# Filler matmuls on TensorE in the FFN slots of the chunked recurrence

A Trainium2 kernel in raw Bass, reviewed for correctness before it was run.

## The reference

~~~python
import numpy as np
import jax
import jax.numpy as jnp
def _softmax(x, axis=-1):
    return jax.nn.softmax(x, axis=axis)
def _gelu(x):
    return jax.nn.gelu(x, approximate=True)
def _silu(x):
    return jax.nn.silu(x)
def _sigmoid(x):
    return jax.nn.sigmoid(x)
def _layernorm(x, axis=-1, eps=1e-05):
    m = jnp.mean(x, axis=axis, keepdims=True)
    v = jnp.var(x, axis=axis, keepdims=True)
    return (x - m) / jnp.sqrt(v + eps)
def _scatter_add(tgt, idx, src, axis=0):
    return tgt.at[idx].add(src)
def _segment_sum(src, seg, n):
    return jax.ops.segment_sum(src, seg, n)
kernel_name = 'mk_adaln_ffn_d1_seqx_r8_8eb6b4'
def setup_inputs(seed: int=0):
    np.random.seed(seed)
    _w = jnp.asarray
    def _rec_inputs():
        import jax
        import jax.numpy as jnp
        _rk = jax.random.key(seed)
        x = -0.0003929 + 0.9999 * jax.random.normal(jax.random.fold_in(_rk, 1), (2, 512, 128), jnp.float32)
        _lenS = 512 - jax.random.randint(jax.random.fold_in(_rk, 7), (2,), 0, max(1, 512 // 4) + 1, jnp.int32)
        _lenS2 = 512 - jax.random.randint(jax.random.fold_in(_rk, 8), (2,), 0, max(1, 512 // 4) + 1, jnp.int32)
        cond_1024 = 0.00513981 + 1.0024 * jax.random.normal(jax.random.fold_in(_rk, 11), (2, 128), jnp.float32)
        return (x, cond_1024)
    x, cond_1024 = _rec_inputs()
    def _L0_cond_setup():
        import jax, jax.numpy as jnp
        import numpy as np
        key = jax.random.key(seed)
        k1, k2, k3, k4 = jax.random.split(key, 4)
        B, L, D = (32, 64, 128)
        scale = 1.0 / np.sqrt(D)
        return {'x': jax.random.normal(k1, (B, L, D), dtype=jnp.float32), 'h0': jax.random.normal(k2, (B, D), dtype=jnp.float32), 'Wx': jax.random.normal(k3, (D, D), dtype=jnp.float32) * scale, 'Wh': jax.random.normal(k4, (D, D), dtype=jnp.float32) * scale}
    _L0_cond_all = _L0_cond_setup()
    _L0_cond_in = {k: v for k, v in _L0_cond_all.items() if k in ('Wx', 'Wh')}
    del _L0_cond_all
    def _L0_ffn_setup():
        import jax, jax.numpy as jnp
        import numpy as np
        DIM = 128
        NUM_EXPERTS = 8
        EXPERT_DIM = 384
        B, S = (1, 256)
        key = jax.random.key(seed)
        ks = jax.random.split(key, 7)
        sd = 0.02
        x = jax.random.normal(ks[0], (B, S, DIM), dtype=jnp.float32)
        Wr = jax.random.normal(ks[1], (DIM, NUM_EXPERTS), dtype=jnp.float32) * sd
        br = jnp.zeros((NUM_EXPERTS,), dtype=jnp.float32)
        W1 = jax.random.normal(ks[2], (NUM_EXPERTS, DIM, EXPERT_DIM), dtype=jnp.float32) * sd
        b1 = jnp.zeros((NUM_EXPERTS, EXPERT_DIM), dtype=jnp.float32)
        W2 = jax.random.normal(ks[3], (NUM_EXPERTS, EXPERT_DIM, DIM), dtype=jnp.float32) * sd
        b2 = jnp.zeros((NUM_EXPERTS, DIM), dtype=jnp.float32)
        return {'x': x, 'Wr': Wr, 'br': br, 'W1': W1, 'b1': b1, 'W2': W2, 'b2': b2}
    _L0_ffn_all = _L0_ffn_setup()
    _L0_ffn_in = {k: v for k, v in _L0_ffn_all.items() if k in ('Wr', 'br', 'W1', 'b1', 'W2', 'b2')}
    del _L0_ffn_all
    return {'x': x, 'cond_1024': cond_1024, 'L0_cond_Wx': _L0_cond_in['Wx'], 'L0_cond_Wh': _L0_cond_in['Wh'], 'L0_ffn_Wr': _L0_ffn_in['Wr'], 'L0_ffn_br': _L0_ffn_in['br'], 'L0_ffn_W1': _L0_ffn_in['W1'], 'L0_ffn_b1': _L0_ffn_in['b1'], 'L0_ffn_W2': _L0_ffn_in['W2'], 'L0_ffn_b2': _L0_ffn_in['b2']}
def reference(x, cond_1024, L0_cond_Wx, L0_cond_Wh, L0_ffn_Wr, L0_ffn_br, L0_ffn_W1, L0_ffn_b1, L0_ffn_W2, L0_ffn_b2):
    import jax
    import jax.numpy as jnp
    def _L0_cond_ref(x, h0, Wx, Wh):
        import jax, jax.numpy as jnp
        import numpy as np
        xp = jnp.einsum('bld,de->ble', x, Wx)
        def step(h, xt):
            h_new = jnp.tanh(xt + h @ Wh)
            return (h_new, h_new)
        _, hs = jax.lax.scan(step, h0, jnp.swapaxes(xp, 0, 1))
        return jnp.swapaxes(hs, 0, 1)
    def _L0_ffn_ref(x, Wr, br, W1, b1, W2, b2):
        import jax, jax.numpy as jnp
        import numpy as np
        DIM = 128
        NUM_EXPERTS = 8
        EXPERT_DIM = 384
        B, S = (1, 256)
        router_logits = x @ Wr + br
        expert_idx = jnp.argmax(router_logits, axis=-1)
        onehot = jax.nn.one_hot(expert_idx, NUM_EXPERTS, dtype=x.dtype)
        h = jax.nn.gelu(jnp.einsum('bsd,edh->bseh', x, W1) + b1, approximate=False)
        y = jnp.einsum('bseh,ehd->bsed', h, W2) + b2
        out = jnp.einsum('bsed,bse->bsd', y, onehot)
        return out
    x = x + _L0_ffn_ref(_L0_cond_ref(x, cond_1024, L0_cond_Wx, L0_cond_Wh), L0_ffn_Wr, L0_ffn_br, L0_ffn_W1, L0_ffn_b1, L0_ffn_W2, L0_ffn_b2)
    return x
_drawn_inputs = setup_inputs
def setup_inputs(seed=0):
    import zlib
    import numpy as np
    out = dict(_drawn_inputs(seed))
    spreads = {'L0_ffn_br': (0.0, 0.1), 'L0_ffn_b1': (0.0, 0.399), 'L0_ffn_b2': (0.0, 0.1)}
    factors = {'cond_1024': 8.0}
    for name, (base, spread) in spreads.items():
        noise = np.random.default_rng([zlib.crc32(name.encode()), seed]).standard_normal(out[name].shape)
        drawn = base * np.exp(spread * noise) if base else spread * noise
        out[name] = jnp.asarray(drawn.astype(out[name].dtype))
    for name, factor in factors.items():
        out[name] = (out[name] * factor).astype(out[name].dtype)
    return out
~~~

## The kernel before

This version passed the check below.

~~~python
import concourse.bass as bass
from concourse import mybir
from concourse.alu_op_type import AluOpType as ALU
from contextlib import ExitStack
F32 = mybir.dt.float32
BF16 = mybir.dt.bfloat16
F16 = mybir.dt.float16
ACT = mybir.ActivationFunctionType
B, T, D = 2, 512, 128
E, H = 8, 384
KB = H // 128
C = 32
N = B * C
NCH = T // C
UP = 2.0 ** 10
S_MASK = 2
S_HM = S_MASK + 2
S_MM = S_HM + 3
ROOM = 8
MM1 = KB * E + KB
MM2 = KB * E + 1
def passes_before(n):
    return 4 * n - 3 * min(n // (E + 1), KB)
def slot_of(n):
    return S_MM + passes_before(n) // ROOM
S_GELU = [slot_of((k + 1) * (E + 1) - 1) + 1 for k in range(KB)]
S_TURN, S_STORE = 1, 2
S_XT, S_XP = 3, (4, 5)
S_XT0, S_XP0 = C - 6, (C - 4, C - 3)
S_W1 = 6
B_STEPS = [S_W1 + 5 + 3 * i for i in range(6)]
assert S_W1 + 3 * E < C
assert slot_of(MM1 + MM2 - 1) < C
assert S_GELU[KB - 1] + 2 < slot_of(MM1 + (KB - 1) * E)
def build(nc, x, cond, Wx, Wh, Wr, br, W1, b1, W2, b2, out):
    ctx = ExitStack()
    with ctx:
        def sb(name, shape, dt=F32):
            return ctx.enter_context(nc.sbuf_tensor(name, shape, dt))
        def ps(name, shape, dt=F32):
            return ctx.enter_context(nc.psum_tensor(name, shape, dt))
        def sem(name):
            return ctx.enter_context(nc.semaphore(name))
        x_sb = sb("x_sb", [N, NCH, D])
        cond_sb = sb("cond_sb", [B, D])
        Wx_sb = sb("Wx_sb", [D, D])
        Wh_sb = sb("Wh_sb", [D, D])
        Wr_sb = sb("Wr_sb", [D, E])
        br_sb = sb("br_sb", [N, E])
        W1_sb = sb("W1_sb", [D, E, H])
        W2_sb = sb("W2_sb", [128, E, KB, D])
        b_sb = sb("b_sb", [128, H + D])
        Wh_up = sb("Wh_up", [D, D])
        Wh_rest = sb("Wh_rest", [D, D])
        Wh_part = sb("Wh_part", [D, 3, D], BF16)
        Wh_16 = sb("Wh_16", [D, D], F16)
        Wr_up = sb("Wr_up", [D, E])
        Wr_rest = sb("Wr_rest", [D, E])
        Wr_part = sb("Wr_part", [D, 3, E], BF16)
        Wr_16 = sb("Wr_16", [D, E], F16)
        br_up = sb("br_up", [N, E])
        W1_rest = sb("W1_rest", [D, E, H])
        W1_part = sb("W1_part", [D, 3, E, H], BF16)
        W1_16 = sb("W1_16", [D, E, H], F16)
        W2_rest = sb("W2_rest", [128, E, KB, D])
        W2_part = sb("W2_part", [128, 3, E, KB, D], BF16)
        W2_16 = sb("W2_16", [128, E, KB, D], F16)
        b_rest = sb("b_rest", [128, H + D])
        b_part = sb("b_part", [128, H + D], BF16)
        ident = sb("ident", [128, 128])
        ident16 = sb("ident16", [128, 128], BF16)
        desc = sb("desc", [N, E])
        x_stage = sb("x_stage", [N, 2, D])
        xT = sb("xT", [D, 2, N])
        h0_up = sb("h0_up", [D, B])
        hi = sb("hi", [D, 2, B, C], F16)
        lo = sb("lo", [D, 2, B, C], F16)
        extreme = sb("extreme", [128, 1 + KB])
        logit = sb("logit", [N, E])
        top = sb("top", [N, 1])
        cand = sb("cand", [N, E])
        first = sb("first", [N, 1])
        onehot = sb("onehot", [128, 4, 32], BF16)
        onehotT = sb("onehotT", [128, N], BF16)
        mask_up = sb("mask_up", [128, E, N], F16)
        mask_one = sb("mask_one", [128, E, N], F16)
        hm_hi = sb("hm_hi", [D, E, N], F16)
        hm_lo = sb("hm_lo", [D, E, N], F16)
        g = sb("g", [128, KB, N])
        g_hi = sb("g_hi", [128, KB, N], F16)
        g_lo = sb("g_lo", [128, KB, N], F16)
        gm_hi = sb("gm_hi", [128, KB, E, N], F16)
        gm_lo = sb("gm_lo", [128, KB, E, N], F16)
        yT = sb("yT", [D, N])
        y_sb = sb("y_sb", [N, 2, D])
        pre = ps("pre", [128, 2, 512])
        state = ps("state", [128, 256, B])
        mask = ps("mask", [128, E, N])
        z = ps("z", [128, 2, 512])
        y = ps("y", [128, 4, 128])
        small = ps("small", [128, 4, 128])
        x0_loaded = sem("x0_loaded")
        x_loaded = sem("x_loaded")
        cond_loaded = sem("cond_loaded")
        wx_loaded = sem("wx_loaded")
        wh_loaded = sem("wh_loaded")
        wr_loaded = sem("wr_loaded")
        w1_loaded = sem("w1_loaded")
        w2_loaded = sem("w2_loaded")
        w2_first_loaded = sem("w2_first_loaded")
        b_loaded = sem("b_loaded")
        ident_zeroed = sem("ident_zeroed")
        ident_ready = sem("ident_ready")
        ident16_ready = sem("ident16_ready")
        desc_ready = sem("desc_ready")
        pads_zeroed = sem("pads_zeroed")
        x_staged = sem("x_staged")
        xT_made = sem("xT_made")
        xT_ready = sem("xT_ready")
        projected = sem("projected")
        h0_made = sem("h0_made")
        h0_ready = sem("h0_ready")
        wh_up_ready = sem("wh_up_ready")
        wh_split = sem("wh_split")
        wh_16_ready = sem("wh_16_ready")
        wr_split = sem("wr_split")
        b_split = sem("b_split")
        w1_cast = sem("w1_cast")
        w1_rest = sem("w1_rest")
        w2_cast = sem("w2_cast")
        w2_split = sem("w2_split")
        summed = sem("summed")
        h_ready = sem("h_ready")
        lo_ready = sem("lo_ready")
        logits_made = sem("logits_made")
        route_step = sem("route_step")
        onehot_ready = sem("onehot_ready")
        onehotT_made = sem("onehotT_made")
        onehotT_ready = sem("onehotT_ready")
        mask_made = sem("mask_made")
        mask_up_ready = sem("mask_up_ready")
        mask_one_ready = sem("mask_one_ready")
        hm_ready = sem("hm_ready")
        z_made = sem("z_made")
        g_ready = sem("g_ready")
        g_lo_ready = sem("g_lo_ready")
        gm_ready = sem("gm_ready")
        y_made = sem("y_made")
        yT_ready = sem("yT_ready")
        y_turned = sem("y_turned")
        y_ready = sem("y_ready")
        stored = [sem(f"stored_{q}") for q in range(2)]
        block = ctx.enter_context(nc.Block())
        def columns(buf, q, s):
            if buf is pre:
                return pre[:, q, s:s + C + 1:C]
            return buf[:, q, :, s]
        def before(q, s):
            return (q, s - 1) if s else (1 - q, C - 1)
        @block.sync
        def _(sp):
            sp.dma_start(x_sb[0:C, 0, :], x[0, 0:C, :]).then_inc(x0_loaded, 16)
            sp.dma_start(Wx_sb[:, :], Wx).then_inc(wx_loaded, 16)
            sp.wait_ge(pads_zeroed, 2)
            sp.dma_start(W1_sb[:, :, :], W1.rearrange("e d h -> d e h")).then_inc(w1_loaded, 16)
            for i in range(3):
                sp.dma_start(b_sb[32 * i:32 * i + E, 0:H], b1).then_inc(b_loaded, 16)
                sp.dma_start(b_sb[32 * i:32 * i + E, H:H + D], b2).then_inc(b_loaded, 16)
            for b in range(B):
                sp.dma_start(x_sb[b * C:(b + 1) * C, 1:NCH, :],
                             x[b, C:T, :].rearrange("(c s) d -> s c d", s=C)).then_inc(x_loaded, 16)
            sp.dma_start(W2_sb[:, :, :, :].rearrange("p e k d -> p (e k) d"),
                         W2.rearrange("e (k p) d -> p (e k) d", p=128)).then_inc(w2_loaded, 16)
            def store(c, q):
                sp.wait_ge(y_ready, c + 1)
                for b in range(B):
                    sp.dma_start(out[b, bass.ds(c * C, C), :],
                                 y_sb[b * C:(b + 1) * C, q, :]).then_inc(stored[q], 16)
            with sp.Fori(0, NCH // 2) as pair:
                for q in range(2):
                    store(2 * pair + q, q)
            for q in range(2):
                sp.wait_ge(stored[q], 16 * B * (NCH // 2))
        @block.gpsimd
        def _(pool):
            def stage_x(c, q):
                pool.wait_ge(xT_made, c - 1)
                nc.gpsimd.tensor_copy(x_stage[:, q, :], x_sb[:, c, :]).then_inc(x_staged, 1)
            def split_w2(k):
                w, rest = W2_sb[:, :, k, :], W2_rest[:, :, k, :]
                nc.gpsimd.tensor_tensor(rest, w, W2_part[:, 0, :, k, :], ALU.subtract).then_inc(w2_split, 1)
                pool.wait_ge(w2_split, 3 * k + 1)
                nc.gpsimd.tensor_copy(W2_part[:, 1, :, k, :], rest).then_inc(w2_split, 1)
                pool.wait_ge(w2_split, 3 * k + 2)
                nc.gpsimd.tensor_tensor(W2_part[:, 2, :, k, :], rest, W2_part[:, 1, :, k, :], ALU.subtract)\
                  .then_inc(w2_split, 1)
            pool.dma_start(cond_sb[:, :], cond).then_inc(cond_loaded, 16)
            nc.gpsimd.memset(ident[:, :], 0.0).then_inc(ident_zeroed, 1)
            nc.gpsimd.memset(b_sb[:, :], 0.0).then_inc(pads_zeroed, 1)
            nc.gpsimd.memset(onehot[:, :, :], 0.0).then_inc(pads_zeroed, 1)
            pool.wait_ge(ident_zeroed, 1)
            nc.gpsimd.affine_select(out=ident[:, :], in_=ident[:, :], compare_op=ALU.not_equal, fill=1.0,
                                    base=0, pattern=[[-1, 128]], channel_multiplier=1).then_inc(ident_ready, 1)
            for e in range(E):
                last = nc.gpsimd.memset(desc[:, e:e + 1], float(E - e))
            last.then_inc(desc_ready, 1)
            pool.dma_start(Wr_sb[:, :], Wr).then_inc(wr_loaded, 16)
            pool.dma_start(br_sb[:, :], br.rearrange("(o e) -> o e", o=1).to_broadcast([N, E])).then_inc(wr_loaded, 16)
            pool.dma_start(W2_part[:, 0, :, :, :].rearrange("p e k d -> p (e k) d"),
                           W2.rearrange("e (k p) d -> p (e k) d", p=128)).then_inc(w2_first_loaded, 16)
            pool.wait_ge(wr_loaded, 32)
            nc.gpsimd.tensor_scalar(Wr_up[:, :], Wr_sb[:, :], UP, None, ALU.mult).then_inc(wr_split, 1)
            nc.gpsimd.tensor_scalar(br_up[:, :], br_sb[:, :], UP, None, ALU.mult).then_inc(wr_split, 1)
            nc.gpsimd.tensor_copy(Wr_16[:, :], Wr_sb[:, :]).then_inc(wr_split, 1)
            pool.wait_ge(wr_split, 3)
            nc.gpsimd.tensor_copy(Wr_part[:, 0, :], Wr_up[:, :]).then_inc(wr_split, 1)
            pool.wait_ge(wr_split, 4)
            nc.gpsimd.tensor_tensor(Wr_rest[:, :], Wr_up[:, :], Wr_part[:, 0, :], ALU.subtract).then_inc(wr_split, 1)
            pool.wait_ge(wr_split, 5)
            nc.gpsimd.tensor_copy(Wr_part[:, 1, :], Wr_rest[:, :]).then_inc(wr_split, 1)
            pool.wait_ge(wr_split, 6)
            nc.gpsimd.tensor_tensor(Wr_part[:, 2, :], Wr_rest[:, :], Wr_part[:, 1, :], ALU.subtract)\
              .then_inc(wr_split, 1)
            pool.wait_ge(x_loaded, 16 * B)
            nc.gpsimd.tensor_copy(x_stage[:, 1, :], x_sb[:, 1, :]).then_inc(x_staged, 1)
            pool.wait_ge(w2_loaded, 16)
            pool.wait_ge(w2_first_loaded, 16)
            split_w2(0)
            stage_x(2, 0)
            split_w2(1)
            stage_x(3, 1)
            split_w2(2)
            with pool.Fori(2, NCH // 2) as pair:
                for q in range(2):
                    stage_x(2 * pair + q, q)
        @block.scalar
        def _(act):
            def step(t, q, s):
                act.wait_ge(summed, t + 1)
                nc.scalar.activation(columns(hi, q, s), columns(pre, q, s), ACT.Tanh, scale=1 / UP)
                nc.scalar.activation(state[:, 0, :], columns(pre, q, s), ACT.Tanh, scale=1 / UP).then_inc(h_ready, 1)
            def ffn_slot(c, s):
                if s == S_MASK + 1:
                    act.wait_ge(mask_made, c + 1)
                    nc.scalar.mul(mask_up[:, :, :], mask[:, :, :], UP).then_inc(mask_up_ready, 1)
                for k in range(KB):
                    if s == S_GELU[k]:
                        act.wait_ge(z_made, KB * c + k + 1)
                        nc.scalar.activation(g_hi[:, k, :], z[:, k % 2, 0:N], ACT.Gelu, scale=1 / UP)
                        nc.scalar.activation(g[:, k, :], z[:, k % 2, 0:N], ACT.Gelu, scale=1 / UP)\
                          .then_inc(g_ready, 1)
            def take_y(c):
                act.wait_ge(y_made, c + 1)
                nc.scalar.mul(yT[:, :], y[:, 0, 0:N], 1 / UP).then_inc(yT_ready, 1)
            def cast_w1(e, i):
                if i == 0:
                    nc.scalar.copy(W1_part[:, 0, e, :], W1_sb[:, e, :]).then_inc(w1_cast, 1)
                elif i == 1:
                    nc.scalar.copy(W1_16[:, e, :], W1_sb[:, e, :]).then_inc(w1_cast, 1)
                else:
                    act.wait_ge(w1_rest, 2 * e + 1)
                    nc.scalar.copy(W1_part[:, 1, e, :], W1_rest[:, e, :]).then_inc(w1_cast, 1)
            def cast_w2(k, experts):
                nc.scalar.copy(W2_16[:, experts, k, :], W2_sb[:, experts, k, :]).then_inc(w2_cast, 1)
            act.dma_start(x_sb[C:2 * C, 0, :], x[1, 0:C, :]).then_inc(x0_loaded, 16)
            act.dma_start(Wh_sb[:, :], Wh).then_inc(wh_loaded, 16)
            act.wait_ge(ident_ready, 1)
            nc.scalar.activation(yT[:, 0:1], ident[:, 0:1], ACT.Gelu)
            act.wait_ge(wh_loaded, 16)
            nc.scalar.copy(Wh_16[:, :], Wh_sb[:, :]).then_inc(wh_16_ready, 1)
            def chunk(c, q, residual=True):
                for s in range(C):
                    step(c * C + s, q, s)
                    if s == 0 and residual:
                        take_y(c - 2)
                    ffn_slot(c - 1, s)
            for s in range(C):
                step(s, 0, s)
                e, i = divmod(s - S_W1, 3)
                if 0 <= e < E:
                    if e == 0 and i == 0:
                        act.wait_ge(w1_loaded, 16)
                    cast_w1(e, i)
            for s in range(C):
                step(C + s, 1, s)
                ffn_slot(0, s)
                k, half = divmod(s - S_HM, 2)
                if 0 <= k < KB:
                    if k == 0 and half == 0:
                        act.wait_ge(w2_loaded, 16)
                    cast_w2(k, slice(half * E // 2, (half + 1) * E // 2))
            with act.Fori(1, NCH // 2) as pair:
                for q in range(2):
                    chunk(2 * pair + q, q)
            for s in range(C):
                if s == 0:
                    take_y(NCH - 2)
                ffn_slot(NCH - 1, s)
            take_y(NCH - 1)
        @block.vector
        def _(dve):
            def low_part(out, v, v_hi, by_product):
                return nc.vector.tensor_tensor_reduce(out=out, in0=v, in1=v_hi, scale=UP, scalar=0.0,
                                                      op0=ALU.subtract, op1=ALU.max, accum_out=extreme[:, by_product:by_product + 1])
            def split_state(t, q, s):
                dve.wait_ge(h_ready, t + 1)
                low_part(columns(lo, q, s), state[:, 0, :], columns(hi, q, s), 0).then_inc(lo_ready, 1)
            def ffn_slot(c, q, s):
                chunk_hi = hi[:, q:q + 1, :, :].rearrange("p o b s -> p o (b s)").to_broadcast([D, E, N])
                chunk_lo = lo[:, q:q + 1, :, :].rearrange("p o b s -> p o (b s)").to_broadcast([D, E, N])
                if s == 0:
                    dve.wait_ge(logits_made, c + 1)
                    nc.vector.tensor_tensor_reduce(out=logit[:, :], in0=small[0:N, 0, 0:E], in1=br_up[:, :],
                                                   scale=1.0, scalar=-3.0e38, op0=ALU.add, op1=ALU.max,
                                                   accum_out=top[:, :]).then_inc(route_step, 1)
                    dve.wait_ge(route_step, 3 * c + 1)
                    nc.vector.scalar_tensor_tensor(cand[:, :], logit[:, :], top[:, 0:1], desc[:, :],
                                                   ALU.is_equal, ALU.mult).then_inc(route_step, 1)
                    dve.wait_ge(route_step, 3 * c + 2)
                    nc.vector.tensor_reduce(first[:, :], cand[:, :], mybir.AxisListType.X, ALU.max)\
                      .then_inc(route_step, 1)
                elif s == 1:
                    dve.wait_ge(route_step, 3 * c + 3)
                    nc.vector.tensor_scalar(onehot[0:N, 0:3, 0:E],
                                            cand[:, :].rearrange("p (o e) -> p o e", o=1).to_broadcast([N, 3, E]),
                                            first[:, 0:1], None, ALU.is_equal).then_inc(onehot_ready, 1)
                if s == S_HM:
                    dve.wait_ge(mask_up_ready, c + 1)
                    nc.vector.tensor_tensor(hm_hi[:, :, :], mask_up[:, :, :], chunk_hi, ALU.mult).then_inc(hm_ready, 1)
                    nc.vector.tensor_scalar(mask_one[:, :, :], mask_up[:, :, :], 1 / UP, None, ALU.mult)\
                      .then_inc(mask_one_ready, 1)
                elif s == S_HM + 1:
                    dve.wait_ge(mask_one_ready, c + 1)
                    nc.vector.tensor_tensor(hm_lo[:, :, :], mask_one[:, :, :], chunk_lo, ALU.mult).then_inc(hm_ready, 1)
                elif s == S_HM + 2:
                    dve.wait_ge(onehotT_made, c + 1)
                    nc.vector.tensor_scalar(onehotT[:, :], small[:, 1, 0:N], UP, None, ALU.mult)\
                      .then_inc(onehotT_ready, 1)
                for k in range(KB):
                    if s == S_GELU[k]:
                        dve.wait_ge(g_ready, KB * c + k + 1)
                        low_part(g_lo[:, k, :], g[:, k, :], g_hi[:, k, :], 1 + k).then_inc(g_lo_ready, 1)
                    elif s == S_GELU[k] + 1:
                        nc.vector.tensor_tensor(gm_hi[:, k, :, :], mask_up[:, :, :],
                                                g_hi[:, k:k + 1, :].to_broadcast([128, E, N]), ALU.mult)\
                          .then_inc(gm_ready, 1)
                    elif s == S_GELU[k] + 2:
                        dve.wait_ge(g_lo_ready, KB * c + k + 1)
                        nc.vector.tensor_tensor(gm_lo[:, k, :, :], mask_one[:, :, :],
                                                g_lo[:, k:k + 1, :].to_broadcast([128, E, N]), ALU.mult)\
                          .then_inc(gm_ready, 1)
            def add_residual(c, q):
                dve.wait_ge(y_turned, c + 1)
                dve.wait_ge(stored[q], (c - q) * (16 * B // 2))
                nc.vector.tensor_tensor(y_sb[:, q, :], y[0:N, 1, :], x_sb[:, c, :], ALU.add).then_inc(y_ready, 1)
            def take_xT(c, q):
                dve.wait_ge(xT_made, c + 1)
                nc.vector.tensor_scalar(xT[:, q, :], y[:, 2, 0:N], UP, None, ALU.mult).then_inc(xT_ready, 1)
            def split_w1(e, i):
                if i == 1:
                    dve.wait_ge(w1_cast, 3 * e + 1)
                    nc.vector.tensor_tensor(W1_rest[:, e, :], W1_sb[:, e, :], W1_part[:, 0, e, :], ALU.subtract)\
                      .then_inc(w1_rest, 1)
                elif i == 3:
                    dve.wait_ge(w1_cast, 3 * e + 3)
                    nc.vector.tensor_tensor(W1_part[:, 2, e, :], W1_rest[:, e, :], W1_part[:, 1, e, :], ALU.subtract)\
                      .then_inc(w1_rest, 1)
            dve.wait_ge(ident_ready, 1)
            nc.vector.tensor_copy(ident16[:, :], ident[:, :]).then_inc(ident16_ready, 1)
            take_xT(0, 0)
            dve.wait_ge(h0_made, 1)
            nc.vector.tensor_scalar(h0_up[:, :], y[:, 3, 0:B], UP, None, ALU.mult).then_inc(h0_ready, 1)
            def split(w, rest, part, done, count):
                nc.vector.tensor_scalar(part[0], w, UP, None, ALU.mult).then_inc(done, 1)
                dve.wait_ge(done, count + 1)
                nc.vector.scalar_tensor_tensor(rest, w, UP, part[0], ALU.mult, ALU.subtract).then_inc(done, 1)
                dve.wait_ge(done, count + 2)
                nc.vector.tensor_copy(part[1], rest).then_inc(done, 1)
                dve.wait_ge(done, count + 3)
                nc.vector.tensor_tensor(part[2], rest, part[1], ALU.subtract).then_inc(done, 1)
            dve.wait_ge(pads_zeroed, 2)
            dve.wait_ge(desc_ready, 1)
            dve.wait_ge(wh_loaded, 16)
            split(Wh_sb[:, :], Wh_rest[:, :], [Wh_part[:, i, :] for i in range(3)], wh_split, 0)
            def first_chunk_slot(s):
                if s == B_STEPS[0]:
                    dve.wait_ge(b_loaded, 16 * 6)
                    nc.vector.tensor_copy(b_part[:, :], b_sb[:, :]).then_inc(b_split, 1)
                elif s == B_STEPS[1]:
                    dve.wait_ge(b_split, 1)
                    nc.vector.tensor_tensor(b_rest[:, 0:H], b_sb[:, 0:H], b_part[:, 0:H], ALU.subtract)\
                      .then_inc(b_split, 1)
                elif s == B_STEPS[2]:
                    nc.vector.tensor_tensor(b_rest[:, H:H + D], b_sb[:, H:H + D], b_part[:, H:H + D],
                                            ALU.subtract).then_inc(b_split, 1)
                elif s in B_STEPS[3:5]:
                    i = B_STEPS.index(s) - 2
                    dve.wait_ge(b_split, 3)
                    nc.vector.tensor_copy(b_part[32 * i:32 * i + 32, :], b_rest[32 * i:32 * i + 32, :])\
                      .then_inc(b_split, 1)
                elif s == B_STEPS[5]:
                    dve.wait_ge(b_split, 5)
                    nc.vector.tensor_tensor(b_part[64:96, :], b_rest[64:96, :], b_part[64:96, :], ALU.subtract)\
                      .then_inc(b_split, 1)
            def chunk(c, q, residual=True, ahead=True):
                for s in range(C):
                    split_state(c * C + s, q, s)
                    ffn_slot(c - 1, 1 - q, s)
                    if s == S_STORE and residual:
                        add_residual(c - 2, q)
                    if s == S_XT and ahead:
                        take_xT(c + 1, 1 - q)
            for s in range(C):
                split_state(s, 0, s)
                for e in range(E):
                    split_w1(e, s - S_W1 - 3 * e)
                first_chunk_slot(s)
                if s == S_XT0:
                    take_xT(1, 1)
            dve.wait_ge(wr_split, 7)
            chunk(1, 1, residual=False)
            for c in range(2, NCH - 2):
                chunk(c, c % 2)
            chunk(NCH - 2, 0)
            chunk(NCH - 1, 1, ahead=False)
            for s in range(C):
                ffn_slot(NCH - 1, 1, s)
                if s == S_STORE:
                    add_residual(NCH - 2, 0)
            add_residual(NCH - 1, 1)
        @block.tensor
        def _(pe):
            def transpose_x(c, q):
                pe.wait_ge(x_staged, c)
                nc.tensor.transpose(y[:, 2, 0:N], x_stage[:, q, :], ident[0:N, 0:N]).then_inc(xT_made, 1)
            def project_x(c, q, half):
                if half == 0:
                    pe.wait_ge(xT_ready, c + 1)
                own = slice(half * D // 2, (half + 1) * D // 2)
                nc.tensor.matmul(pre[own, q, 0:N], Wx_sb[:, own], xT[:, q, :], start=True, stop=True)
            def add(out, parts, v_hi, w_16, v_lo, start, stop):
                for i in (0, 1, 2):
                    nc.tensor.matmul(out, parts[i], v_hi, start=start and i == 0, stop=False)
                return nc.tensor.matmul(out, w_16, v_lo, start=False, stop=stop)
            def step(t, q, s):
                def add_state(part, state_part):
                    return nc.tensor.matmul(columns(pre, q, s), part, state_part, start=False, stop=True,
                                            skip_group_check=True)
                pe.wait_ge(h_ready, t)
                for i in (2, 1, 0):
                    add_state(Wh_part[:, i, :], columns(hi, *before(q, s)))
                for f in range(2):
                    nc.tensor.matmul(pre[:, q, 256:320], Wh_16[:, :], Wh_16[:, 0:64], start=False, stop=True, skip_group_check=True)
                pe.wait_ge(lo_ready, t)
                add_state(Wh_16[:, :], columns(lo, *before(q, s))).then_inc(summed, 1)
            def product(c, n):
                if n < MM1:
                    k, e = divmod(n, E + 1)
                    if e == 0 and k == 0:
                        pe.wait_ge(hm_ready, 2 * (c + 1))
                    elif e == 0 and k >= 2:
                        pe.wait_ge(g_ready, KB * c + k - 1)
                    if e < E:
                        cols = slice(k * 128, (k + 1) * 128)
                        add(z[:, k % 2, 0:N], [W1_part[:, i, e, cols] for i in range(3)], hm_hi[:, e, :],
                            W1_16[:, e, cols], hm_lo[:, e, :], start=(e == 0), stop=False)
                    else:
                        if k == 0:
                            pe.wait_ge(onehotT_ready, c + 1)
                        nc.tensor.matmul(z[:, k % 2, 0:N], b_part[:, k * 128:(k + 1) * 128], onehotT[:, :],
                                         start=False, stop=True).then_inc(z_made, 1)
                else:
                    k, e = divmod(n - MM1, E)
                    if k < KB:
                        if e == 0:
                            pe.wait_ge(gm_ready, 2 * (KB * c + k + 1))
                        add(y[:, 0, 0:N], [W2_part[:, i, e, k, :] for i in range(3)], gm_hi[:, k, e, :],
                            W2_16[:, e, k, :], gm_lo[:, k, e, :], start=(k == 0 and e == 0), stop=False)
                    else:
                        nc.tensor.matmul(y[:, 0, 0:N], b_part[:, H:H + D], onehotT[:, :], start=False, stop=True)\
                          .then_inc(y_made, 1)
            def turn_y(c):
                pe.wait_ge(yT_ready, c + 1)
                nc.tensor.transpose(y[0:N, 1, :], yT[:, :], ident[:, :]).then_inc(y_turned, 1)
            def ffn_slot(c, q, s, first=False):
                if s == 0:
                    chunk_hi = hi[:, q, :, :].rearrange("p b s -> p (b s)")
                    chunk_lo = lo[:, q, :, :].rearrange("p b s -> p (b s)")
                    for i in range(3):
                        nc.tensor.matmul(small[0:N, 0, 0:E], chunk_hi, Wr_part[:, i, :], start=(i == 0), stop=False)
                    nc.tensor.matmul(small[0:N, 0, 0:E], chunk_lo, Wr_16[:, :], start=False, stop=True)\
                      .then_inc(logits_made, 1)
                if s == S_MASK:
                    pe.wait_ge(onehot_ready, c + 1)
                    for e in range(E):
                        last = nc.tensor.matmul(mask[:, e, :], onehot[:, 0, e:e + 1].to_broadcast([128, 128]),
                                                ident16[:, 0:N], start=True, stop=True)
                    last.then_inc(mask_made, 1)
                elif s == S_MASK + 1:
                    nc.tensor.matmul(small[:, 1, 0:N], onehot[:, :, :].rearrange("p i e -> p (i e)"),
                                     ident16[:, 0:N], start=True, stop=True).then_inc(onehotT_made, 1)
                elif s >= S_MM:
                    for n in range(MM1 + MM2):
                        if slot_of(n) != s:
                            continue
                        if first and n == 0:
                            pe.wait_ge(w1_cast, 3 * E)
                            pe.wait_ge(w1_rest, 2 * E)
                            pe.wait_ge(b_split, 6)
                        if first and n >= MM1 and (n - MM1) % E == 0 and (n - MM1) // E < KB:
                            pe.wait_ge(w2_cast, 2 * ((n - MM1) // E + 1))
                            pe.wait_ge(w2_split, 3 * ((n - MM1) // E + 1))
                        product(c, n)
            pe.wait_ge(ident_ready, 1)
            pe.wait_ge(x0_loaded, 16 * B)
            nc.tensor.transpose(y[:, 2, 0:N], x_sb[:, 0, :], ident[0:N, 0:N]).then_inc(xT_made, 1)
            pe.wait_ge(cond_loaded, 16)
            pe.wait_ge(xT_ready, 1)
            nc.tensor.transpose(y[:, 3, 0:B], cond_sb[:, :], ident[0:B, 0:B]).then_inc(h0_made, 1)
            pe.wait_ge(wx_loaded, 16)
            project_x(0, 0, 0)
            project_x(0, 0, 1)
            pe.wait_ge(wh_loaded, 16)
            pe.wait_ge(h0_ready, 1)
            nc.tensor.matmul(columns(pre, 0, 0), Wh_sb[:, :], h0_up[:, :], start=False, stop=True,
                             skip_group_check=True).then_inc(summed, 1)
            pe.wait_ge(wh_split, 4)
            pe.wait_ge(wh_16_ready, 1)
            def chunk(c, q, first=False, residual=True, ahead=True):
                for s in range(C):
                    step(c * C + s, q, s)
                    for f in range(0):
                        nc.tensor.matmul(pre[:, 1-q, 256:320], Wh_16[:, :], Wh_16[:, 0:64], start=False, stop=True, skip_group_check=True)
                    if s == 0 and first:
                        pe.wait_ge(wr_split, 7)
                    ffn_slot(c - 1, 1 - q, s, first)
                    if s == S_TURN and residual:
                        turn_y(c - 2)
                    if ahead:
                        if s == S_XT:
                            if residual:
                                pe.wait_ge(y_ready, c - 1)
                            transpose_x(c + 1, 1 - q)
                        elif s in S_XP:
                            project_x(c + 1, 1 - q, S_XP.index(s))
            for s in range(C):
                if s:
                    step(s, 0, s)
                if s == S_XT0:
                    transpose_x(1, 1)
                elif s in S_XP0:
                    project_x(1, 1, S_XP0.index(s))
            chunk(1, 1, first=True, residual=False)
            for c in range(2, NCH - 2):
                chunk(c, c % 2)
            chunk(NCH - 2, 0)
            chunk(NCH - 1, 1, ahead=False)
            pe.wait_ge(lo_ready, T)
            for s in range(C):
                ffn_slot(NCH - 1, 1, s)
                if s == S_TURN:
                    turn_y(NCH - 2)
            turn_y(NCH - 1)
_INS = ["x", "cond_1024", "L0_cond_Wx", "L0_cond_Wh", "L0_ffn_Wr", "L0_ffn_br", "L0_ffn_W1", "L0_ffn_b1",
        "L0_ffn_W2", "L0_ffn_b2"]
_OUTS = [((B, T, D), "float32")]
def kernel(**inputs):
    import numpy as _np
    import concourse.bacc as _bacc
    from concourse import mybir as _mybir
    from concourse.bass_utils import run_bass_kernel_spmd as _run
    nc = _bacc.Bacc("TRN2", target_bir_lowering=False, num_devices=1)
    arrays, args = {}, []
    for name in _INS:
        a = _np.ascontiguousarray(inputs[name])
        arrays[f"in_{name}_dram"] = a
        args.append(nc.dram_tensor(f"in_{name}_dram", a.shape, _mybir.dt.from_np(a.dtype), kind="ExternalInput").ap())
    for i, (shape, dtype) in enumerate(_OUTS):
        dt = _mybir.dt.from_np(_np.dtype(dtype))
        args.append(nc.dram_tensor(f"out_{i}_dram", shape, dt, kind="ExternalOutput").ap())
    build(nc, *args)
    r = _run(nc, [arrays], core_ids=[0])
    got = tuple(r.results[0][f"out_{i}_dram"] for i in range(len(_OUTS)))
    return got[0]
~~~

## The change

The recurrence leaves TensorE idle between steps, and idle gaps let its clock gate fall back to half rate. The change adds two filler matmuls, whose results nobody reads, after the FFN work of each light slot of a chunk. They go into spare columns 256:320 of the `pre` bank that the current chunk is not summing in. Slots that already carry expert matmuls get none, and an empty filler loop is left in the first chunk.

~~~diff
--- before.py
+++ after.py
@@ -528,13 +528,13 @@
             pe.wait_ge(wh_16_ready, 1)
             def chunk(c, q, first=False, residual=True, ahead=True):
                 for s in range(C):
                     step(c * C + s, q, s)
-                    for f in range(0):
-                        nc.tensor.matmul(pre[:, 1-q, 256:320], Wh_16[:, :], Wh_16[:, 0:64], start=False, stop=True, skip_group_check=True)
                     if s == 0 and first:
                         pe.wait_ge(wr_split, 7)
                     ffn_slot(c - 1, 1 - q, s, first)
+                    for f in range(2 if s < S_MM or s>slot_of(MM1+MM2-1) else 0):
+                        nc.tensor.matmul(pre[:, 1-q, 256:320], Wh_16[:, :], Wh_16[:, 0:64], start=False, stop=True, skip_group_check=True)
                     if s == S_TURN and residual:
                         turn_y(c - 2)
                     if ahead:
                         if s == S_XT:
@@ -545,8 +545,10 @@
                             project_x(c + 1, 1 - q, S_XP.index(s))
             for s in range(C):
                 if s:
                     step(s, 0, s)
+                    for f in range(0):
+                        nc.tensor.matmul(pre[:, 1, 256:320], Wh_16[:, :], Wh_16[:, 0:64], start=s<=S_XP0[0], stop=True, skip_group_check=True)
                 if s == S_XT0:
                     transpose_x(1, 1)
                 elif s in S_XP0:
                     project_x(1, 1, S_XP0.index(s))
~~~

## The check

The check is the build for the chip, then a run in the instruction-level simulator with its race detector on. The run must end, and the outputs must be finite and agree with the reference within bounds. The ways it can end:

A. it passes
B. a data race: two accesses to the same memory (SBUF, PSUM or DRAM) that nothing orders, a PSUM bank conflict among them
C. a semaphore race: a wait that different increments can meet, or an increment or clear that is not ordered with a wait and can change what the wait sees
D. deadlock or hang: instructions wait on each other for ever, whether the build finds the cycle, the simulator stops, or the run times out
E. NaN or inf turns up in an output or on the way
F. wrong values: finite, but they differ from the reference by more than the check allows
G. a read of memory that was never written or still holds another tile's data, or an access out of bounds
H. the build refuses the kernel: no space, an operand or instruction that the hardware rules do not allow, or a check of the builder such as low-precision accumulation
I. the chip stops the program with an error

## The review, before the run

**What is emitted.** `S_MM` = 2+2+3 = 7. `MM1` = 27 and `MM2` = 25, so the last product is n = 51. `passes_before(51)` = 204−9 = 195, and 195//8 = 24, which gives slot 31. `s>slot_of(...)` is therefore never true for s < 32. The fillers run only at s = 0..6, two each, in chunks 1..15. Both `range(0)` loops emit nothing, so the odd `start=s<=S_XP0[0]` is dead.

**Bank `pre[:, 1-q]` against ScalarE.** This is the main risk, since that bank belonged to the previous chunk. Its last readers are the two Tanh activations at s = 31 of chunk c−1, and the second carries `h_ready`. The first filler of chunk c comes after `step(c*C, q, 0)`, which has executed `pe.wait_ge(h_ready, t)` with t = 32c. All 32c earlier steps have finished reading by then. During chunk c ScalarE reads only bank q. It returns to bank 1-q in chunk c+1 behind `summed`, which a later matmul of the in-order TensorE raises. `project_x` at s = 4 and 5 already relies on this ordering for the same bank. VectorE never touches `pre`.

**Accumulated data.** The fillers use columns 256:320. The recurrence uses `s:s+C+1:C`, at most column 63. The fillers carry `start=False`, so they clear no written-bits and cannot drop the projection in columns 0:64.

**Written-bits in the middle of the projection.** This place deserves the least trust.
- At s = 4 the fillers precede `project_x` half 0, whose start clears bank 1-q on partitions 0–63.
- At s = 5 the first filler covers all 128 partitions. It overwrites on the lower two quadrants and accumulates on the upper two. Half 1 then clears the upper two.
- At s = 6 the roles are reversed.
- The PSUM page of the Trainium skill gives clearing per bank and quadrant, with add or overwrite decided by the bit, so the mixture is legal. No group is open, because `project_x` has `start=True, stop=True` and the fillers have `stop=True, skip_group_check=True`. Only a simulator that refuses mixed bits would object.

**Uninitialised reads.** In chunk 1 the fillers hit bank 0, whose columns 256:320 were overwritten by the in-step filler of chunk 0 after `project_x(0,0,*)` cleared the bits. In chunk 2 they hit bank 1, filled in the same way during chunk 1 after `project_x(1,1,*)` at slots 28 and 29. No NaN is accumulated. Sums of `Wh_16`ᵀ`Wh_16` stay small between clears, and no engine reads them.

**Operands.** `Wh_16` is written once, and `pe.wait_ge(wh_16_ready, 1)` precedes all chunks. K = 128, M = 128, N = 64 in fp16 fits one bank. The in-step filler has the same form.

**Semaphores and deadlock.** The fillers neither wait nor increment, so every count is unchanged: `summed`, `h_ready`, `lo_ready`, `xT_made`, `y_ready`. The chunk loop on TensorE is unrolled in Python, so there are no loop registers to consider.

**Other shared banks under shifted timing.**
- `y`: `turn_y` waits on `yT_ready`, `transpose_x` on `y_ready`, and `project_x` on `xT_ready`.
- `small`: the second write follows `onehot_ready`. The next chunk's write follows `onehotT_ready`.
- `mask`: reuse is gated through `hm_ready`, which depends on `mask_up_ready`.
- `z`: reuse is gated by `g_ready`, and across chunks by `gm_ready`.
- `state`: ScalarE overwrites after `summed`, which follows `lo_ready`.

None of these depends on how long TensorE takes.

**Last chunk.** `ahead=False` means no projection. The fillers write bank 0, which nobody reads again.

**Numerics.** The values in columns 0:64 and the order of their sums are unchanged.

Chances: A 93%, B 2%, C 0.5%, D 0.5%, E 0.5%, F 1%, G 1%, H 1%, I 0.5%.

Forecast: A.

## The result

The version passed the check.

## An earlier try

An earlier version of this change failed with a data race:

~~~text
PsumBankConflict: PSUM bank conflict (core 0): Activation READ(pre) and the earlier PE WRITE(pre) both use PSUM bank 1, partitions 0-31, and nothing orders them: the earlier instruction is PE instruction #206 and engine Activation is only synchronized with PE instructions through #200. Two engines may not access one 2048-byte PSUM bank within the same 32-partition quadrant at the same time, reads included and whether or not their bytes overlap (here partitions 0-127 on PE and 0-127 on Activation): the bank is one single-ported RAM per partition and the hardware does not arbitrate. On trn2 the NEFF runs to completion and NRT reports TRAINIUM_NC_ERROR_TYPE_PSUM_COLLISION (NRT_EXEC_COMPLETED_WITH_ERR, code 1004), a colliding read can return corrupted data and a colliding Activation or DVE write is mostly dropped; measured for every pairing of a PE write, an Activation read or write and a DVE read or write in one block, clean across quadrants and across banks. Order the two with a semaphore wait, or put them on different banks. (neuron-cc's scheduler fences such pairs, in a pass concourse does not run; Tile serializes the accesses to each PSUM bank.)
[cut]
~~~

From that version to this one:

~~~diff
--- before.py
+++ after.py
@@ -533,7 +533,7 @@
                         pe.wait_ge(wr_split, 7)
                     ffn_slot(c - 1, 1 - q, s, first)
                     for f in range(2 if s < S_MM or s>slot_of(MM1+MM2-1) else 0):
-                        nc.tensor.matmul(pre[:, q, 256:320], Wh_16[:, :], Wh_16[:, 0:64], start=False, stop=True, skip_group_check=True)
+                        nc.tensor.matmul(pre[:, 1-q, 256:320], Wh_16[:, :], Wh_16[:, 0:64], start=False, stop=True, skip_group_check=True)
                     if s == S_TURN and residual:
                         turn_y(c - 2)
                     if ahead:
@@ -547,7 +547,7 @@
                 if s:
                     step(s, 0, s)
                     for f in range(0):
-                        nc.tensor.matmul(pre[:, 1, 256:320], Wh_16[:, :], Wh_16[:, 0:64], start=False, stop=True, skip_group_check=True)
+                        nc.tensor.matmul(pre[:, 1, 256:320], Wh_16[:, :], Wh_16[:, 0:64], start=s<=S_XP0[0], stop=True, skip_group_check=True)
                 if s == S_XT0:
                     transpose_x(1, 1)
                 elif s in S_XP0:
~~~

## Which parts matter

Each of these was run through the same check:

- the change without its part at lines 532 to 533 (from `for f in range(0):`) of the kernel before: passed the check
- the change without its part at lines 537 to 537 (from `if s == S_TURN and residual:`) of the kernel before: passed the check
- the change without its part at lines 549 to 549 (from `if s == S_XT0:`) of the kernel before: passed the check

## Why

The change emits two filler matmuls in each of slots 0 to 6 of chunks 1 to 15 and nothing else. The last product has n = 51. `passes_before(51)` is 195 and 195 // 8 is 24, so its slot is 31 and `s>slot_of(MM1+MM2-1)` is never true. Both `range(0)` loops emit nothing.

**The bank against ScalarE.** The fillers write `pre[:, 1-q, 256:320]`, in the bank that the previous chunk summed in.
- ScalarE's last reads of that bank are the two Tanh activations of step 32c−1. The second ends with `.then_inc(h_ready, 1)`.
- Chunk c begins with `step(c * C + s, q, s)`, whose first emitted instruction is `pe.wait_ge(h_ready, t)` with t = 32c. Every earlier activation has therefore finished before the first filler.
- In every chunk but the last, ScalarE returns to that bank at step 32(c+1), behind `act.wait_ge(summed, t + 1)`. The matmul that raises that count comes after all of chunk c's fillers in TensorE's order.

**The slip that breaks it.** The earlier try wrote `pre[:, q, 256:320]`, in the current chunk's bank. There the fillers follow the matmul carrying `.then_inc(summed, 1)`. That increment is what lets ScalarE read the bank, so the read and the fillers were unordered. The tool reported `PsumBankConflict`, with Activation "only synchronized with PE instructions through #200" and the offending write at #206. Disjoint columns did not help, because the rule holds "whether or not their bytes overlap". The two versions also differ in a `start=` argument, but that sits in a `range(0)` loop. The bank index is the only difference in emitted code.

**The older fillers inside `step`.** They do write bank `q` and are safe. They come after the `h_ready` wait and before the matmul that increments `summed`, so ScalarE's wait covers them.

**Data and written-bits.** `start=False` matters because `project_x` fills columns 0:64 of the same bank in slots 4 and 5, and fillers follow in slots 5 and 6. A filler with `start=True` there would clear the bits of the fresh projection. In chunk c+1 the first `start=False` matmul of each step would then overwrite that step's columns of the projection where the bits were cleared, giving wrong values (not run). With `start=False` the fillers touch only columns 256:320, which no engine reads. Between the two halves of the projection a filler overwrites on some partitions and accumulates on others. The passing run shows that the simulator accepts this.

**First use.** In chunk 1 the fillers reach bank 0, whose columns 256:320 were overwritten by chunk 0's in-step fillers after `project_x(0, 0, ...)` cleared the bits. In chunk 2 they reach bank 1, prepared the same way in chunk 1 after `project_x(1, 1, ...)`. No unwritten value is accumulated.

**Semaphores.** The fillers neither wait nor increment, so no count moves.

**What the evidence leaves open.** The three runs with a part left out all passed. They show that no part is needed for correctness, and that removing the empty loop or adding the other one changes nothing the check sees. None of them tests the bank choice; the earlier try does. Whether the fillers save any time is not shown. Since nothing reads their columns, the output comparison says nothing about their values.

## On a chip

The pass leaves open whether two short fillers in seven slots of a chunk keep TensorE's clock up, since no timing is shown. For bank safety, the PSUM page of the Trainium skill reports different banks clean on trn2, and the code orders ScalarE's reads of the bank that the fillers write against those fillers by `h_ready` and `summed`.

## The review in hindsight

The review was right. The deciding step was the paragraph on bank `pre[:, 1-q]`. It named ScalarE's last reader, the `h_ready` count of 32c that TensorE waits for before the first filler, and the later matmul that raises `summed`. The earlier try failed on this very ordering with the other bank index.

The written-bits account, slot by slot through `project_x`, also holds. It was named as the place of least trust, with the reservation that "Only a simulator that refuses mixed bits would object". The pass closed that.

One omission is real but small. The review says "The in-step filler has the same form" when checking operands. It does not say why that filler may use bank `q` while one placed after `ffn_slot` may not: the former precedes the matmul with `.then_inc(summed, 1)`, the latter follows it. That contrast would have shown how narrow the margin is.

## What to carry to other kernels

When dummy matmuls are added to keep TensorE busy, find the increment that releases each PSUM bank to a reader, and check whether the new write comes before or after it. After it, the write must either wait until that reader has finished or go elsewhere, for example to another bank, because unused columns of the same bank and quadrant still conflict. In either place, check also that the write is ordered after the bank's earlier readers and before its later ones. Then check that the write cannot clear written-bits of live data in its bank: by the PSUM page of the Trainium skill, a matmul that starts a group clears them over the whole bank in every quadrant it writes.
